# A change to a kernel

A Trainium2 kernel in raw Bass. Each change is traced through the code before it is run; then its result is given, and at the end why.

## The inputs

From the reference program:

~~~python
kernel_name = 'mk_metaformer_d1_conv_nchw768_r4_2f63f2'
_drawn_inputs = setup_inputs
def setup_inputs(seed: int=0):
    np.random.seed(seed)
    _w = jnp.asarray
    def _rec_inputs():
        import jax
        import jax.numpy as jnp
        _gk = jax.random.key(seed)
        x = -0.0002221 + 1 * jax.random.normal(jax.random.fold_in(_gk, 1), (8, 192, 16, 16), jnp.float32)
        return x
    x = _rec_inputs()
    def _L0_conv_setup():
        import jax, jax.numpy as jnp
        import numpy as np
        K = 7
        PAD = K // 2
        EPS = 1e-12
        def _offsets():
            offs = []
            offs += [(i, i) for i in range(K)]
            offs += [(i, K // 2) for i in range(K)]
            offs += [(i, K - 1 - i) for i in range(K)]
            offs += [(K // 2, i) for i in range(K)]
            return offs
        key = jax.random.key(seed)
        k1, k2, k3 = jax.random.split(key, 3)
        B, C, H, W = (8, 192, 16, 16)
        OUT_C = 192
        feature = jax.random.normal(k1, (B, C, H, W), dtype=jnp.float32)
        conv_w = jax.random.normal(k2, (OUT_C, C + 4 * K), dtype=jnp.float32) * 0.02
        conv_b = jax.random.normal(k3, (OUT_C,), dtype=jnp.float32) * 0.02
        return {'feature': feature, 'conv_w': conv_w, 'conv_b': conv_b}
    _L0_conv_all = _L0_conv_setup()
    _L0_conv_in = {k: v for k, v in _L0_conv_all.items() if k in ('conv_w', 'conv_b')}
    del _L0_conv_all
    def _L0_ffn_setup():
        import jax, jax.numpy as jnp
        import numpy as np
        E = 8
        TOP_K = 2
        CAP_RATIO = 1.2
        key = jax.random.key(seed)
        k1, k2, k3, k4 = jax.random.split(key, 4)
        B, L, D, H = (2, 512, 192, 512)
        x = jax.random.normal(k1, (B, L, D), dtype=jnp.float32)
        Wg = jax.random.normal(k2, (D, E), dtype=jnp.float32) * 0.02
        W1 = jax.random.normal(k3, (E, D, 2 * H), dtype=jnp.float32) * 0.02
        W2 = jax.random.normal(k4, (E, H, D), dtype=jnp.float32) * 0.02
        return {'x': x, 'Wg': Wg, 'W1': W1, 'W2': W2}
    _L0_ffn_all = _L0_ffn_setup()
    _L0_ffn_in = {k: v for k, v in _L0_ffn_all.items() if k in ('Wg', 'W1', 'W2')}
    del _L0_ffn_all
    return {'x': x, 'L0_conv_conv_w': _L0_conv_in['conv_w'], 'L0_conv_conv_b': _L0_conv_in['conv_b'], 'L0_ffn_Wg': _L0_ffn_in['Wg'], 'L0_ffn_W1': _L0_ffn_in['W1'], 'L0_ffn_W2': _L0_ffn_in['W2']}
def setup_inputs(seed=0):
    import zlib
    import numpy as np
    out = dict(_drawn_inputs(seed))
    spreads = {}
    factors = {'L0_conv_conv_b': 2.894, 'L0_ffn_Wg': 5.361, 'L0_ffn_W1': 4.639, 'L0_ffn_W2': 4.642}
    for name, (base, spread) in spreads.items():
        noise = np.random.default_rng([zlib.crc32(name.encode()), seed]).standard_normal(out[name].shape)
        drawn = base * np.exp(spread * noise) if base else spread * noise
        out[name] = jnp.asarray(drawn.astype(out[name].dtype))
    for name, factor in factors.items():
        out[name] = (out[name] * factor).astype(out[name].dtype)
    return out
~~~

## The kernel

This version passes the check below. Parts that the changes do not touch are left out, as marked.

~~~python
from contextlib import ExitStack
import numpy as np
import concourse.bass as bass
from concourse import mybir
F32 = mybir.dt.float32
F32R = mybir.dt.float32r
BF16 = mybir.dt.bfloat16
I32 = mybir.dt.int32
U32 = mybir.dt.uint32
ALU = mybir.AluOpType
ACT = mybir.ActivationFunctionType
AX_X = mybir.AxisListType.X
P = 128
IMAGES, C, SIDE = 8, 192, 16
PIXELS = SIDE * SIDE
TOKENS = IMAGES * PIXELS
CB = C - P
TILES = 4
GROUP = TILES * P
GROUPS = TOKENS // GROUP
K = 7
PAD = K // 2
NCORR = 4 * K
REACH = PAD * SIDE + PAD
SPAN = 2 * REACH + 1
WIN = P + 2 * REACH
SKEW = WIN + 1
E, TOPK, H = 8, 2, 512
CAP = int(1.2 * TOKENS / E)
SLOT_TILES = -(-TOPK * CAP // P)
SLOTS = SLOT_TILES * P
USED = TOPK * CAP
CHUNKS = [(0, (USED // 2 + 1) // 2 * 2), ((USED // 2 + 1) // 2 * 2, USED)]
CHUNK = CHUNKS[0][1]
ROW = C + 2
NH = H // P
MISS = float(1 << 20)
LOWEST = -3.0e38
C_IDENT = 0
C_UPPER = C_IDENT + P
C_REV = C_UPPER + P
C_MASK = C_REV + E
C_KOFF = C_MASK + TILES * NCORR
C_TOK = C_KOFF + TILES * TOPK
C_SIGN = C_TOK + GROUPS * TILES
C_SPARE = C_SIGN + SLOT_TILES
C_ALL = C_SPARE + SLOT_TILES
def constants():
    c = np.zeros((P, C_ALL), np.float32)
    p = np.arange(P)
    c[:, C_IDENT:C_IDENT + P] = np.eye(P)
    c[:, C_UPPER:C_UPPER + P] = p[:, None] < p[None, :]
    c[:, C_REV:C_REV + E] = E - np.arange(E)
    offsets = [(i, i) for i in range(K)] + [(i, PAD) for i in range(K)]
    offsets += [(i, K - 1 - i) for i in range(K)] + [(PAD, i) for i in range(K)]
    for t in range(TILES):
        pixel = (t * P + p) % PIXELS
        for n, (r, s) in enumerate(offsets):
            y, x = pixel // SIDE + r - PAD, pixel % SIDE + s - PAD
            c[:, C_MASK + t * NCORR + n] = (y >= 0) & (y < SIDE) & (x >= 0) & (x < SIDE)
        for k in range(TOPK):
            c[:, C_KOFF + t * TOPK + k] = E * SLOTS + k * CAP
    for t in range(GROUPS * TILES):
        c[:, C_TOK + t] = t * P + p
    for t in range(SLOT_TILES):
# ... lines 66 to 77 left out
def metaformer_kernel(nc, x, conv_wt, wg, w1, w2, consts, out):
    gram_dram = nc.dram_tensor("gram_dram", [GROUPS, TILES, P * SKEW], F32, kind="Internal").ap()
    table = nc.dram_tensor("slot_table", [E * SLOTS, ROW], F32, kind="Internal").ap()
    with ExitStack() as ctx:
        def sb(name, shape, dt=F32):
            return ctx.enter_context(nc.sbuf_tensor(name, shape, dt))
        def sem(name):
            return ctx.enter_context(nc.semaphore(name))
        bank = [ctx.enter_context(nc.psum_tensor(f"bank{i}", [P, 512], F32)) for i in range(8)]
        cst = sb("cst", [P, C_ALL])
        ident = cst[:, C_IDENT:C_IDENT + P]
        rev = cst[:, C_REV:C_REV + E]
        mask = cst[:, C_MASK:C_KOFF].rearrange("p (t n) -> p t n", t=TILES)
        koff = cst[:, C_KOFF:C_TOK]
        sign = cst[:, C_SIGN:C_SPARE]
        spare = cst[:, C_SPARE:C_ALL]
        before = sb("before", [P, P], BF16)
        ones = sb("ones", [P, P], BF16)
        eps_c = sb("eps_c", [P, 1])
        eps_t = sb("eps_t", [P, 1])
# ... lines 98 to 101 left out
        empty = sb("empty", [P, SLOT_TILES, ROW])
        def pair(name, shape, dt=F32):
            return [sb(f"{name}{b}", shape, dt) for b in range(2)]
        NT = GROUPS * TILES
        xt = sb("xt", [P, NT, C])
# ... lines 107 to 117 left out
        mv_b = sb("mv_b", [P, NT, 2])
# ... lines 119 to 125 left out
        inv_norm = sb("inv_norm", [P, NT])
        sd_b = sb("sd_b", [P, NT])
        rstd_b = sb("rstd_b", [P, NT])
        row = pair("row", [P, TILES, ROW])
        tt_a = sb("tt_a", [P, GROUP])
        tt_b = sb("tt_b", [CB, GROUP])
        lg = sb("lg", [P, TILES, E])
        lg2 = sb("lg2", [P, TILES, E])
        top = sb("top", [P, TILES, TOPK])
        is_top = sb("is_top", [P, TILES, E])
        ranked = sb("ranked", [P, TILES, E])
        pick = sb("pick", [P, TILES, TOPK])
        onehot = sb("onehot", [P, TILES, TOPK, E], BF16)
        seen = sb("seen", [P, NT + 1, TOPK * E], BF16)
        place_e = sb("place_e", [P, TILES * TOPK, E])
        place = sb("place", [P, TILES * TOPK])
        miss = sb("miss", [P, TILES * TOPK])
        region = sb("region", [P, TILES * TOPK])
# ... lines 144 to 167 left out
        cst_in = sem("cst_in"); conv_in = sem("conv_in"); gate_in = sem("gate_in")
        w_in = [sem(f"w_in{b}") for b in range(2)]
        rows_in = [sem(f"rows_in{b}") for b in range(2)]
        fills = sem("fills"); cst_ready = sem("cst_ready"); before_ready = sem("before_ready"); passed = sem("passed"); v_step = sem("v_step")
# ... lines 172 to 177 left out
        conv_done = sem("conv_done"); x1_ready = sem("x1_ready"); x1_out = sem("x1_out")
        var_b = sem("var_b"); sqrt_b = sem("sqrt_b"); tn_ready = sem("tn_ready")
        t_turned = sem("t_turned"); tt_ready = sem("tt_ready"); logits_done = sem("logits_done")
        choice_ready = sem("choice_ready"); place_done = sem("place_done")
        slot_ready = sem("slot_ready"); table_out = sem("table_out")
        w_hi = sem("w_hi"); w_lo = sem("w_lo"); rows_turned = sem("rows_turned")
        x_hi = sem("x_hi"); x_lo = sem("x_lo"); h_done = sem("h_done")
# ... lines 185 to 189 left out
        SCATTERS = 16 * TILES * TOPK
        W_LOADS = 16 * 4
        HT = NH * 2
# ... lines 193 to 195 left out
                    (raw_2[b][:, :].rearrange("p (k n) -> p k n", k=NH), w_2[b][:, :, 0, :], w_2[b][:, :, 1, :])]
        BLOCKS = [(c, j) for c in range(2) for j in range(NH)]
        FULL = (SLOT_TILES - 1) * P
        SLOTS_IN_TIME = range(-2, GROUPS + 1)
        def valid(g):
            return 0 <= g < GROUPS
        def alone(eng):
            eng.sem_inc(passed, 1)
# ... lines 204 to 210 left out
        def _(sp):
            xv = x.rearrange("(t p) c -> p t c", p=P)
            ov = out[0:TOKENS, :].rearrange("(t p) c -> p t c", p=P)
            sp.dma_start(xt[:, 0:TILES, :], xv[:, 0:TILES, :]).then_inc(x_first, 16)
            sp.dma_start(cst[:, :], consts).then_inc(cst_in, 16)
            sp.dma_start(xt[:, TILES:, :], xv[:, TILES:, :]).then_inc(x_rest, 16)
            sp.dma_start(conv_a[:, :], conv_wt[0:P, :]).then_inc(conv_in, 16)
            sp.dma_start(conv_b[:, :], conv_wt[P:, :]).then_inc(conv_in, 16)
            sp.dma_start(wg_a[:, :], wg[0:P, :]).then_inc(gate_in, 16)
            sp.dma_start(wg_b[:, :], wg[P:, :]).then_inc(gate_in, 16)
            def load_weights(e, b):
                w1e = w1[bass.ds(e, 1), :, :].rearrange("e k n -> (e k) n")
                w2e = w2[bass.ds(e, 1), :, :].rearrange("e (k p) n -> (e p) k n", p=P)
                sp.dma_start(raw_b[b][0:CB, :], w1e[P:C, :]).then_inc(w_in[b], 16)
                sp.dma_start(raw_b[b][CB:P, :], w1e[P:C, :]).then_inc(w_in[b], 16)
                sp.dma_start(raw_a[b][:, :], w1e[0:P, :]).then_inc(w_in[b], 16)
                sp.dma_start(raw_2[b][:, :].rearrange("p (k n) -> p k n", k=NH), w2e).then_inc(w_in[b], 16)
            def load_rows(e, b):
                te = table[bass.ds(e * SLOTS, SLOTS), :].rearrange("(t p) r -> p t r", p=P)
                sp.dma_start(rows[b][:, :, 0:C], te[:, :, 0:C]).then_inc(rows_in[b], 16)
                sp.dma_start(rows[b][:, :, C:], te[:, :, P:]).then_inc(rows_in[b], 16)
            def gram_round(g):
                b, turn = g % 2, g // 2
                for h in range(2):
                    sp.wait_ge(gram_sb, 2 * g + h + 1)
                    sp.dma_start(gram_dram[g, 2 * h:2 * h + 2, 0:P * WIN].rearrange("t (p w) -> p t w", w=WIN),
                                 gram[b][:, 2 * h:2 * h + 2, :]).then_inc(gram_out[b], 16)
                sp.wait_ge(gram_out[b], 32 * (turn + 1))
                if g >= 2:
                    sp.wait_ge(corr_ready, g - 1)
                sp.dma_start(near[b][:, :, :], gram_dram[g, :, :].rearrange("t (p s) -> p t s", s=SKEW)[:, :, 0:SPAN]
                             ).then_inc(near_in[b], 16)
            def store_x1(g):
                sp.wait_ge(x1_ready, g + 1)
                tiles = slice(g * TILES, (g + 1) * TILES)
                sp.dma_start(ov[:, tiles, :], xt[:, tiles, :]).then_inc(x1_out, 16)
            load_weights(0, 0)
            for s in SLOTS_IN_TIME:
                if valid(s + 1):
                    gram_round(s + 1)
                if s == 0:
                    load_weights(1, 1)
                if valid(s):
                    store_x1(s)
            sp.wait_ge(table_out, 16 * E + SCATTERS * GROUPS)
            load_rows(0, 0)
            def expert(e, half, b, first, last):
                if last:
                    return
                if not first:
                    sp.wait_ge(w_hi, 3 * e)
                    sp.wait_ge(w_lo, 3 * e)
                    load_weights(e + 1, 1 - b)
                    sp.wait_ge(added, 16 * SLOT_TILES * e)
                load_rows(e + 1, 1 - b)
            experts(sp, expert)
            sp.wait_ge(x1_out, 16 * GROUPS)
            sp.wait_ge(added, 16 * SLOT_TILES * E)
        @block.gpsimd
        def _(pool):
            G = nc.gpsimd
# ... lines 272 to 277 left out
            G.memset(ones[:, :], 1.0)
            G.memset(seen[:, 0, :], 0.0)
            G.memset(empty[:, :, :], 0.0).then_inc(fills, 1)
            def fill_table():
                pool.wait_ge(cst_in, 16)
                pool.wait_ge(fills, 1)
                G.tensor_copy(empty[:, :, C].bitcast(I32), spare).then_inc(cst_ready, 1)
                pool.wait_ge(cst_ready, 1)
                for e in range(E):
                    pool.dma_start(table[e * SLOTS:(e + 1) * SLOTS, :].rearrange("(t p) r -> p t r", p=P),
                                   empty[:, :, :]).then_inc(table_out, 16)
            def copy_f(g):
                pool.wait_ge(f_ready, g + 1)
                if g >= 2:
                    pool.wait_ge(c_turned, g - 1)
                G.tensor_copy(fc[g % 2][:, :, 0:CB], f[g % 2][:, :, P:C]).then_inc(fc_copied, 1)
            def scatter(g):
                pool.wait_ge(slot_ready, g + 1)
                pool.wait_ge(table_out, 16 * E + SCATTERS * g)
                for t in range(TILES):
                    for k in range(TOPK):
                        n = t * TOPK + k
                        G.indirect_dma_start(
                            out=table, out_offset=bass.IndirectOffsetOnAxis(ap=slot[g % 2][:, n:n + 1], axis=0),
                            in_=row[g % 2][:, t, :], in_offset=None,
                            bounds_check=E * SLOTS - 1, oob_is_err=False).then_inc(table_out, 16)
            def split_lo(e, b):
                for n, (raw, hi, lo) in enumerate(layers(b)):
                    pool.wait_ge(w_hi, 3 * e + n + 1)
                    G.tensor_tensor(lo, raw, hi.bitcast(F32), ALU.subtract).then_inc(w_lo, 1)
            for s in SLOTS_IN_TIME:
                if valid(s + 2):
                    copy_f(s + 2)
                if s == -2:
                    fill_table()
                if s == -1:
                    split_lo(0, 0)
                if valid(s - 1):
                    scatter(s - 1)
            def expert(e, half, b, first, last):
                if not last:
                    split_lo(e + 1, 1 - b)
                for t in range(SLOT_TILES):
                    m = min(P, USED - t * P)
                    pool.wait_ge(y_ready, SLOT_TILES * e + t + 1)
                    if t == 0 and first:
                        pool.wait_ge(x1_out, 16 * GROUPS)
                    if t == 0 and not first:
                        pool.wait_ge(added, 16 * SLOT_TILES * e)
                    alone(pool)
                    nc.gpsimd.indirect_dma_start(
                        out=out, out_offset=bass.IndirectOffsetOnAxis(
                            ap=rows[b][0:m, t, C + CB:C + CB + 1].bitcast(U32), axis=0),
                        in_=y[0:m, t, :], in_offset=None, compute_op=ALU.add).then_inc(added, 16)
            experts(pool, expert)
        @block.scalar
        def _(s):
            def tiles(g):
                return slice(g * TILES, (g + 1) * TILES)
            def deviation(g):
                s.wait_ge(var_a, g + 1)
                nc.scalar.activation(sd_a[:, tiles(g)], mv_a[:, tiles(g), 1], ACT.Sqrt, bias=eps_c[:, :])
                nc.scalar.activation(len_a[:, tiles(g)], mv_a[:, tiles(g), 1], ACT.Sqrt,
                                     scale=float(C)).then_inc(sqrt_a, 1)
            def features(g):
                s.wait_ge(q_ready, g + 1)
                if g >= 2:
                    s.wait_ge(f_turned, g - 1)
                    s.wait_ge(fc_copied, g - 1)
                for t in range(TILES):
                    n = g * TILES + t
                    last = nc.scalar.activation(f[g % 2][:, t, :], xt[:, n, :], ACT.Identity,
                                                bias=shift_a[:, n:n + 1], scale=q_a[:, n:n + 1])
                last.then_inc(f_ready, 1)
            def take_features(g):
                s.wait_ge(f_turned, g + 1)
                if g >= 2:
                    s.wait_ge(conv_done, g - 1)
                nc.scalar.copy(ft_a[g % 2][:, REACH:REACH + GROUP], bank[0][:, :])
                nc.scalar.copy(ft_b[g % 2][:, REACH:REACH + GROUP], bank[1][0:CB, :]).then_inc(ft_ready, 1)
            def take_gram(g):
                if g >= 2:
                    s.wait_ge(gram_out[g % 2], 32 * (g // 2))
                for h in range(2):
                    s.wait_ge(gram_done, 2 * g + h + 1)
                    nc.scalar.copy(gram[g % 2][:, 2 * h:2 * h + 2, :],
                                   bank[2 + h][:, :].rearrange("p (t w) -> p t w", t=2)[:, :, 0:WIN]).then_inc(gram_sb, 1)
            def take_corr(g):
                s.wait_ge(c_turned, g + 1)
                nc.scalar.copy(ct[:, :], bank[4][0:CB + NCORR + 1, :]).then_inc(ct_ready, 1)
            def deviation_b(g):
                s.wait_ge(var_b, g + 1)
                nc.scalar.activation(sd_b[:, tiles(g)], mv_b[:, tiles(g), 1], ACT.Sqrt,
                                     bias=eps_t[:, :]).then_inc(sqrt_b, 1)
            def take_tokens(g):
                s.wait_ge(t_turned, g + 1)
                nc.scalar.copy(tt_a[:, :], bank[7][:, :])
                nc.scalar.copy(tt_b[:, :], bank[4][0:CB, :]).then_inc(tt_ready, 1)
            def split_hi(half, b, which):
                raw, hi, _ = layers(b)[which]
                if which == 0:
                    s.wait_ge(w_in[b], W_LOADS * (half + 1))
                nc.scalar.copy(hi, raw).then_inc(w_hi, 1)
            s.wait_ge(fills, 1)
            for at in SLOTS_IN_TIME:
                if valid(at - 1):
                    take_tokens(at - 1)
                if valid(at + 1):
                    take_gram(at + 1)
                if valid(at + 2):
                    deviation(at + 2)
                if valid(at):
                    take_corr(at)
                if valid(at + 2):
                    features(at + 2)
                    take_features(at + 2)
                if at == -1:
                    for which in range(3):
                        split_hi(0, 0, which)
                if valid(at):
                    deviation_b(at)
            def slots_hi(e, go):
                s.wait_ge(rows_turned, 2 * e + go + 1)
                if go == 0:
                    nc.scalar.copy(xh_a[:, 0:FULL], bank[6][:, :]).then_inc(x_hi, 1)
                    nc.scalar.copy(x_b[:, 0:FULL], bank[7][:, :]).then_inc(x_hi, 1)
                else:
                    nc.scalar.copy(xh_a[:, FULL:USED], bank[6][:, 0:USED - FULL]).then_inc(x_hi, 1)
                    nc.scalar.copy(x_b[:, FULL:USED], bank[6][:, P:P + USED - FULL]).then_inc(x_hi, 1)
            slots_hi(0, 0)
            slots_hi(0, 1)
            def expert(e, half, b, first, last):
                s.wait_ge(arg_ready, e + 1)
                nc.scalar.activation(th[:, :], arg[:, :], ACT.Tanh, scale=0.5).then_inc(th_ready, 1)
                def hidden_hi(n):
                    c, j = BLOCKS[n]
# ... lines 414 to 447 left out
        def _(v):
            V = nc.vector
            step = Count(0)
            def tiles(g):
                return slice(g * TILES, (g + 1) * TILES)
            def then(ins):
                ins.then_inc(v_step, step.up())
                v.wait_ge(v_step, step.now)
            def stats(g):
                v.wait_ge(x_first if g == 0 else x_rest, 16)
                for t in range(g * TILES, (g + 1) * TILES):
                    last = V.bn_stats(stat_a[:, t, :], xt[:, t, :])
                then(last)
                for t in range(g * TILES, (g + 1) * TILES):
                    last = V.bn_aggr(mv_a[:, t, :], stat_a[:, t, :])
                last.then_inc(var_a, 1)
            def scales(g):
                n = tiles(g)
                v.wait_ge(sqrt_a, g + 1)
                then(V.reciprocal(rstd_a[:, n], sd_a[:, n]))
                then(V.tensor_tensor(nrm_a[:, n], len_a[:, n], rstd_a[:, n], ALU.mult))
                then(V.tensor_scalar(norm[:, n], nrm_a[:, n], 1e-12, None, ALU.max))
                then(V.reciprocal(inv_norm[:, n], norm[:, n]))
                then(V.tensor_tensor(q_a[:, n], rstd_a[:, n], inv_norm[:, n], ALU.mult))
                V.scalar_tensor_tensor(out=shift_a[:, n], in0=mv_a[:, n, 0], scalar=-1.0, in1=q_a[:, n],
                                       op0=ALU.mult, op1=ALU.mult).then_inc(q_ready, 1)
            def correlations(g):
                b = g % 2
                v.wait_ge(near_in[b], 16 * (g // 2 + 1))
                for n, (start, pitch) in enumerate([(0, SIDE + 1), (PAD, SIDE),
                                                    (2 * PAD, SIDE - 1), (PAD * SIDE, 1)]):
                    last = V.tensor_tensor(picked[:, :, n * K:(n + 1) * K],
                                           near[b][:, :, start:start + (K - 1) * pitch + 1:pitch],
                                           mask[:, :, n * K:(n + 1) * K], ALU.mult)
                if g >= 2:
                    v.wait_ge(c_turned, g - 1)
                V.tensor_copy(fc[b][:, :, CB + NCORR:], inv_norm[:, tiles(g)].unsqueeze(2))
                then(last)
                V.tensor_tensor(fc[b][:, :, CB:CB + NCORR], picked[:, :, :],
                                inv_norm[:, tiles(g)].unsqueeze(2).broadcast_to([P, TILES, NCORR]),
                                ALU.mult).then_inc(corr_ready, 1)
            def residual(g):
                b = g % 2
                v.wait_ge(conv_done, g + 1)
                for t in range(TILES):
                    n = g * TILES + t
                    last = V.scalar_tensor_tensor(out=xt[:, n, :], in0=bank[5 + t // 2][:, 256 * (t % 2):256 * (t % 2) + C],
                                                  scalar=norm[:, n:n + 1], in1=xt[:, n, :],
                                                  op0=ALU.mult, op1=ALU.add)
                last.then_inc(x1_ready, 1)
                v.wait_ge(x1_ready, g + 1)
                for n in range(g * TILES, (g + 1) * TILES):
                    last = V.bn_stats(stat_b[:, n, :], xt[:, n, :])
                then(last)
                for n in range(g * TILES, (g + 1) * TILES):
                    last = V.bn_aggr(mv_b[:, n, :], stat_b[:, n, :])
                last.then_inc(var_b, 1)
                v.wait_ge(sqrt_b, g + 1)
                then(V.reciprocal(rstd_b[:, tiles(g)], sd_b[:, tiles(g)]))
                if g >= 2:
                    v.wait_ge(table_out, 16 * E + SCATTERS * (g - 1))
                V.tensor_copy(row[b][:, :, C].bitcast(I32), cst[:, C_TOK + g * TILES:C_TOK + (g + 1) * TILES])
                for t in range(TILES):
                    n = g * TILES + t
                    last = V.tensor_scalar(row[b][:, t, 0:C], xt[:, n, :], mv_b[:, n, 0:1], rstd_b[:, n:n + 1],
                                           ALU.subtract, ALU.mult)
                last.then_inc(tn_ready, 1)
            def choose(g):
                v.wait_ge(logits_done, g + 1)
                then(V.tensor_copy(lg[:, :, :], bank[7][:, 0:TILES * E].rearrange("p (t e) -> p t e", t=TILES)))
                src = lg
                for k in range(TOPK):
                    then(V.tensor_reduce(top[:, :, k:k + 1], src[:, :, :], AX_X, ALU.max))
                    then(V.tensor_tensor(is_top[:, :, :], src[:, :, :], top[:, :, k:k + 1].broadcast_to([P, TILES, E]),
                                         ALU.is_equal))
                    then(V.tensor_tensor(ranked[:, :, :], is_top[:, :, :], rev.unsqueeze(1).broadcast_to([P, TILES, E]),
                                         ALU.mult))
                    then(V.tensor_reduce(pick[:, :, k:k + 1], ranked[:, :, :], AX_X, ALU.max))
                    then(V.tensor_tensor(onehot[:, :, k, :], ranked[:, :, :],
                                         pick[:, :, k:k + 1].broadcast_to([P, TILES, E]), ALU.is_equal))
                    if k == 0:
                        then(V.scalar_tensor_tensor(out=lg2[:, :, :], in0=onehot[:, :, 0, :], scalar=LOWEST,
                                                    in1=lg[:, :, :], op0=ALU.mult, op1=ALU.add))
                        src = lg2
                for t in range(TILES):
                    n = g * TILES + t
                    V.tensor_tensor(seen[:, n + 1, :], seen[:, n, :],
                                    onehot[:, t, :, :].rearrange("p k e -> p (k e)"), ALU.add).then_inc(choice_ready, 1)
                    if t == 0:
                        V.tensor_tensor(row[g % 2][:, :, C + 1], top[:, :, 1], top[:, :, 0], ALU.subtract)
                    if t == 1:
                        V.scalar_tensor_tensor(out=region[:, :], in0=pick[:, :, :].rearrange("p t k -> p (t k)"),
                                               scalar=-float(SLOTS), in1=koff, op0=ALU.mult, op1=ALU.add)
                    v.wait_ge(choice_ready, n + 1)
            def find_slots(g):
                v.wait_ge(place_done, g + 1)
                then(V.tensor_tensor(place_e[:, :, :],
                                     bank[7][:, 2 * P:2 * P + TILES * TOPK * E].rearrange("p (n e) -> p n e", e=E),
                                     onehot[:, :, :, :].rearrange("p t k e -> p (t k) e"), ALU.mult))
                then(V.tensor_reduce(place[:, :], place_e[:, :, :], AX_X, ALU.add))
                V.tensor_scalar(miss[:, :], place[:, :], float(CAP), MISS, ALU.is_ge, ALU.mult)
                then(V.tensor_tensor(slot_f[:, :], place[:, :], region[:, :], ALU.add))
                V.tensor_tensor(slot[g % 2][:, :], slot_f[:, :], miss[:, :], ALU.add).then_inc(slot_ready, 1)
            for s in SLOTS_IN_TIME:
                if valid(s):
                    correlations(s)
                if valid(s + 2):
                    stats(s + 2)
                    scales(s + 2)
                if s == -1:
                    v.wait_ge(fills, 1)
                    v.wait_ge(cst_in, 16)
                    V.tensor_copy(before[:, :], cst[:, C_UPPER:C_UPPER + P]).then_inc(before_ready, 1)
                if valid(s - 1):
                    choose(s - 1)
                if valid(s):
                    residual(s)
                if valid(s - 1):
                    find_slots(s - 1)
            def slots_lo(e, go):
                a, z = (0, FULL) if go == 0 else (FULL, USED)
                src_b = bank[7] if go == 0 else bank[6]
                off_b = 0 if go == 0 else P
                v.wait_ge(x_hi, 4 * e + 2 * go + 1 + go)
                V.tensor_tensor(xl_a[:, a:z], bank[6][:, 0:z - a], xh_a[:, a:z].bitcast(F32),
                                ALU.subtract).then_inc(x_lo, 1)
                v.wait_ge(x_hi, 4 * e + 2 * go + 2)
                V.tensor_tensor(x_b[CB:P, a:z], src_b[CB:P, off_b:off_b + z - a], x_b[CB:P, a:z].bitcast(F32),
                                ALU.subtract).then_inc(x_lo, 1)
            slots_lo(0, 0)
            slots_lo(0, 1)
            def expert(e, half, b, first, last):
                v.wait_ge(rows_in[b], 32 * (half + 1))
                V.tensor_tensor(arg[:, :], rows[b][:, :, C + CB + 1], sign, ALU.mult).then_inc(arg_ready, 1)
                v.wait_ge(th_ready, e + 1)
                V.tensor_scalar(wt[b][:, :], th[:, :], 0.5, 0.5, ALU.mult, ALU.add).then_inc(wt_ready, 1)
                def hidden_lo(n):
                    c, j = BLOCKS[n]
                    lo, hi = CHUNKS[c]
                    v.wait_ge(a_hi, HT * e + n + 1)
                    V.tensor_tensor(al[:, j, lo:hi], act[n % 3][:, 0:hi - lo], ah[:, j, lo:hi].bitcast(F32),
                                    ALU.subtract).then_inc(a_lo, 1)
                for n, (c, j) in enumerate(BLOCKS):
                    lo, hi = CHUNKS[c]
# ... lines 592 to 594 left out
                    V.tensor_tensor(act[n % 3][:, 0:hi - lo], bank[2 * (n % 2)][:, 0:hi - lo],
                                    sil[n % 2][:, 0:hi - lo], ALU.mult).then_inc(act_ready, 1)
                    if n >= 1:
                        hidden_lo(n - 1)
# ... lines 599 to 620 left out
        def _(pe):
            T = nc.tensor
            def turn_f(g):
                pe.wait_ge(f_ready, g + 1)
                for t in range(TILES):
                    T.transpose(bank[0][:, t * P:(t + 1) * P], f[g % 2][:, t, 0:P], ident)
                    last = T.transpose(bank[1][0:CB, t * P:(t + 1) * P], f[g % 2][:, t, P:C], ident)
                last.then_inc(f_turned, 1)
            def grams(g):
                pe.wait_ge(ft_ready, g + 1)
                if g >= 1:
                    pe.wait_ge(gram_sb, 2 * g)
                fa, fb = ft_a[g % 2], ft_b[g % 2]
                for t in range(TILES):
                    o = bank[2 + t // 2][:, 256 * (t % 2):256 * (t % 2) + WIN]
                    own = slice(REACH + t * P, REACH + (t + 1) * P)
                    win = slice(t * P, t * P + WIN)
                    T.matmul(o, fa[:, own], fa[:, win], start=True, stop=False)
                    last = T.matmul(o, fb[:, own], fb[:, win], start=False, stop=True)
                    if t % 2:
                        last.then_inc(gram_done, 1)
            def turn_corr(g):
                pe.wait_ge(fc_copied, g + 1)
                pe.wait_ge(corr_ready, g + 1)
                for t in range(TILES):
                    last = T.transpose(bank[4][0:CB + NCORR + 1, t * P:(t + 1) * P], fc[g % 2][:, t, :], ident)
                last.then_inc(c_turned, 1)
            def conv(g):
                if g == 0:
                    pe.wait_ge(conv_in, 32)
                pe.wait_ge(ct_ready, g + 1)
                for t in range(TILES):
                    o = bank[5 + t // 2][:, 256 * (t % 2):256 * (t % 2) + C]
                    T.matmul(o, ft_a[g % 2][:, REACH + t * P:REACH + (t + 1) * P], conv_a[:, :], start=True, stop=False)
                    last = T.matmul(o, ct[:, t * P:(t + 1) * P], conv_b[:, :], start=False, stop=True)
                last.then_inc(conv_done, 1)
            def turn_tokens(g):
                pe.wait_ge(tn_ready, g + 1)
                if g >= 1:
                    pe.wait_ge(slot_ready, g)
                for t in range(TILES):
                    T.transpose(bank[7][:, t * P:(t + 1) * P], row[g % 2][:, t, 0:P], ident)
                    last = T.transpose(bank[4][0:CB, t * P:(t + 1) * P], row[g % 2][:, t, P:C], ident)
                last.then_inc(t_turned, 1)
            def logits(g):
                if g == 0:
                    pe.wait_ge(gate_in, 32)
                pe.wait_ge(tt_ready, g + 1)
                for t in range(TILES):
                    o = bank[7][:, t * E:(t + 1) * E]
                    T.matmul(o, tt_a[:, t * P:(t + 1) * P], wg_a[:, :], start=True, stop=False)
                    last = T.matmul(o, tt_b[:, t * P:(t + 1) * P], wg_b[:, :], start=False, stop=True)
                last.then_inc(logits_done, 1)
            def places(g):
                if g == 0:
                    pe.wait_ge(before_ready, 1)
                pe.wait_ge(choice_ready, TILES * (g + 1))
                o = bank[7][:, 2 * P:2 * P + TILES * TOPK * E]
                T.matmul(o, before[:, :], onehot[:, :, :, :].rearrange("p t k e -> p (t k e)"), start=True, stop=False)
                T.matmul(o, ones[:, :], seen[:, g * TILES:(g + 1) * TILES, :].rearrange("p t n -> p (t n)"),
                         start=False, stop=True).then_inc(place_done, 1)
            pe.wait_ge(cst_in, 16)
            for s in SLOTS_IN_TIME:
                if valid(s - 1):
                    turn_tokens(s - 1)
                if valid(s + 1):
                    grams(s + 1)
                if valid(s - 1):
                    logits(s - 1)
                if valid(s):
                    turn_corr(s)
                    conv(s)
                if valid(s + 2):
                    turn_f(s + 2)
                if valid(s - 1):
                    places(s - 1)
            def turn_rows(e, half, b, go):
                if go == 0:
                    pe.wait_ge(rows_in[b], 32 * (half + 1))
                    for t in range(SLOT_TILES - 1):
                        T.transpose(bank[6][:, t * P:(t + 1) * P], rows[b][:, t, 0:P], ident)
                        last = T.transpose(bank[7][:, t * P:(t + 1) * P], rows[b][:, t, P:P + 2 * CB], ident)
                else:
                    pe.wait_ge(x_lo, 4 * e + 1)
                    T.transpose(bank[6][:, 0:P], rows[b][:, SLOT_TILES - 1, 0:P], ident)
                    last = T.transpose(bank[6][:, P:2 * P], rows[b][:, SLOT_TILES - 1, P:P + 2 * CB], ident)
                last.then_inc(rows_turned, 1)
            turn_rows(0, 0, 0, 0)
            turn_rows(0, 0, 0, 1)
            def expert(e, half, b, first, last):
                pe.wait_ge(w_hi, 3 * e + 3)
                pe.wait_ge(w_lo, 3 * e + 3)
                pe.wait_ge(x_lo, 4 * e + 4)
                for n, (c, j) in enumerate(BLOCKS):
                    lo, hi = CHUNKS[c]
                    if n >= 2 or not first:
                        pe.wait_ge(act_ready, HT * e + n - 1)
                    for half_h in range(2):
                        o = bank[2 * (n % 2) + half_h][:, 0:hi - lo]
# ... lines 720 to 748 left out
def kernel(x, L0_conv_conv_w, L0_conv_conv_b, L0_ffn_Wg, L0_ffn_W1, L0_ffn_W2):
# ... lines 750 to 760 left out
    args = [nc.dram_tensor(n, a.shape, mybir.dt.from_np(a.dtype), kind="ExternalInput").ap() for n, a in arrays.items()]
    out = nc.dram_tensor("out", (TOKENS + SLOTS, C), F32, kind="ExternalOutput").ap()
# ... lines 763 to 767 left out
~~~

## The check

Each version is built for the chip and then run in the instruction-level simulator with its race detector on. The run must end, and the outputs must be finite and agree with the reference within bounds. A version can fail by a data race, a semaphore race, a deadlock, NaN or inf, wrong values, a read of memory that it has not written, or a refusal by the build. The simulator fills memory that was never written with NaN and refuses most reads of bytes that still belong to an earlier tile.

## Change 1, to the kernel above

~~~diff
--- before.py
+++ after.py
@@ -38,8 +38,8 @@
 LOWEST = -3.0e38
 C_IDENT = 0
 C_UPPER = C_IDENT + P
-C_REV = C_UPPER + P
-C_MASK = C_REV + E
+C_IOTA = C_UPPER + P
+C_MASK = C_IOTA + E
 C_KOFF = C_MASK + TILES * NCORR
 C_TOK = C_KOFF + TILES * TOPK
 C_SIGN = C_TOK + GROUPS * TILES
@@ -50,7 +50,7 @@
     p = np.arange(P)
     c[:, C_IDENT:C_IDENT + P] = np.eye(P)
     c[:, C_UPPER:C_UPPER + P] = p[:, None] < p[None, :]
-    c[:, C_REV:C_REV + E] = E - np.arange(E)
+    c[:, C_IOTA:C_IOTA + E] = np.arange(E)
     offsets = [(i, i) for i in range(K)] + [(i, PAD) for i in range(K)]
     offsets += [(i, K - 1 - i) for i in range(K)] + [(PAD, i) for i in range(K)]
     for t in range(TILES):
@@ -59,7 +59,7 @@
             y, x = pixel // SIDE + r - PAD, pixel % SIDE + s - PAD
             c[:, C_MASK + t * NCORR + n] = (y >= 0) & (y < SIDE) & (x >= 0) & (x < SIDE)
         for k in range(TOPK):
-            c[:, C_KOFF + t * TOPK + k] = E * SLOTS + k * CAP
+            c[:, C_KOFF + t * TOPK + k] = k * CAP
     for t in range(GROUPS * TILES):
         c[:, C_TOK + t] = t * P + p
     for t in range(SLOT_TILES):
@@ -86,7 +86,7 @@
         bank = [ctx.enter_context(nc.psum_tensor(f"bank{i}", [P, 512], F32)) for i in range(8)]
         cst = sb("cst", [P, C_ALL])
         ident = cst[:, C_IDENT:C_IDENT + P]
-        rev = cst[:, C_REV:C_REV + E]
+        iota = cst[:, C_IOTA:C_IOTA + E]
         mask = cst[:, C_MASK:C_KOFF].rearrange("p (t n) -> p t n", t=TILES)
         koff = cst[:, C_KOFF:C_TOK]
         sign = cst[:, C_SIGN:C_SPARE]
@@ -126,17 +126,17 @@
         inv_norm = sb("inv_norm", [P, NT])
         sd_b = sb("sd_b", [P, NT])
         rstd_b = sb("rstd_b", [P, NT])
+        shift_b = sb("shift_b", [P, NT])
+        warm = sb("warm", [P, 1])
         row = pair("row", [P, TILES, ROW])
         tt_a = sb("tt_a", [P, GROUP])
         tt_b = sb("tt_b", [CB, GROUP])
-        lg = sb("lg", [P, TILES, E])
-        lg2 = sb("lg2", [P, TILES, E])
-        top = sb("top", [P, TILES, TOPK])
-        is_top = sb("is_top", [P, TILES, E])
-        ranked = sb("ranked", [P, TILES, E])
+        top = sb("top", [P, TILES, 8])
+        top_e = sb("top_e", [P, TILES, 8], U32)
         pick = sb("pick", [P, TILES, TOPK])
         onehot = sb("onehot", [P, TILES, TOPK, E], BF16)
-        seen = sb("seen", [P, NT + 1, TOPK * E], BF16)
+        seen = sb("seen", [P, GROUPS, TOPK * E], BF16)
+        chosen = sb("chosen", [P, TOPK * E])
         place_e = sb("place_e", [P, TILES * TOPK, E])
         place = sb("place", [P, TILES * TOPK])
         miss = sb("miss", [P, TILES * TOPK])
@@ -178,7 +178,7 @@
         conv_done = sem("conv_done"); x1_ready = sem("x1_ready"); x1_out = sem("x1_out")
         var_b = sem("var_b"); sqrt_b = sem("sqrt_b"); tn_ready = sem("tn_ready")
         t_turned = sem("t_turned"); tt_ready = sem("tt_ready"); logits_done = sem("logits_done")
-        choice_ready = sem("choice_ready"); place_done = sem("place_done")
+        choice_ready = sem("choice_ready"); place_done = sem("place_done"); tn_half = sem("tn_half"); seen_ready = sem("seen_ready"); shift_ready = sem("shift_ready")
         slot_ready = sem("slot_ready"); table_out = sem("table_out")
         w_hi = sem("w_hi"); w_lo = sem("w_lo"); rows_turned = sem("rows_turned")
         x_hi = sem("x_hi"); x_lo = sem("x_lo"); h_done = sem("h_done")
@@ -196,7 +196,7 @@
                     (raw_2[b][:, :].rearrange("p (k n) -> p k n", k=NH), w_2[b][:, :, 0, :], w_2[b][:, :, 1, :])]
         BLOCKS = [(c, j) for c in range(2) for j in range(NH)]
         FULL = (SLOT_TILES - 1) * P
-        SLOTS_IN_TIME = range(-2, GROUPS + 1)
+        SLOTS_IN_TIME = range(GROUPS + 3)
         def valid(g):
             return 0 <= g < GROUPS
         def alone(eng):
@@ -244,14 +244,13 @@
                 sp.wait_ge(x1_ready, g + 1)
                 tiles = slice(g * TILES, (g + 1) * TILES)
                 sp.dma_start(ov[:, tiles, :], xt[:, tiles, :]).then_inc(x1_out, 16)
-            load_weights(0, 0)
             for s in SLOTS_IN_TIME:
-                if valid(s + 1):
-                    gram_round(s + 1)
-                if s == 0:
-                    load_weights(1, 1)
-                if valid(s):
-                    store_x1(s)
+                if valid(s - 1):
+                    gram_round(s - 1)
+                if s in (2, 4):
+                    load_weights(s // 2 - 1, s // 2 - 1)
+                if valid(s - 2):
+                    store_x1(s - 2)
             sp.wait_ge(table_out, 16 * E + SCATTERS * GROUPS)
             load_rows(0, 0)
             def expert(e, half, b, first, last):
@@ -278,12 +277,14 @@
             G.memset(ones[:, :], 1.0)
             G.memset(seen[:, 0, :], 0.0)
             G.memset(empty[:, :, :], 0.0).then_inc(fills, 1)
-            def fill_table():
-                pool.wait_ge(cst_in, 16)
-                pool.wait_ge(fills, 1)
-                G.tensor_copy(empty[:, :, C].bitcast(I32), spare).then_inc(cst_ready, 1)
-                pool.wait_ge(cst_ready, 1)
-                for e in range(E):
+            EARLY = 5
+            def fill_table(first, last):
+                if first == 0:
+                    pool.wait_ge(cst_in, 16)
+                    pool.wait_ge(fills, 1)
+                    G.tensor_copy(empty[:, :, C].bitcast(I32), spare).then_inc(cst_ready, 1)
+                    pool.wait_ge(cst_ready, 1)
+                for e in range(first, last):
                     pool.dma_start(table[e * SLOTS:(e + 1) * SLOTS, :].rearrange("(t p) r -> p t r", p=P),
                                    empty[:, :, :]).then_inc(table_out, 16)
             def copy_f(g):
@@ -306,14 +307,15 @@
                     pool.wait_ge(w_hi, 3 * e + n + 1)
                     G.tensor_tensor(lo, raw, hi.bitcast(F32), ALU.subtract).then_inc(w_lo, 1)
             for s in SLOTS_IN_TIME:
-                if valid(s + 2):
-                    copy_f(s + 2)
-                if s == -2:
-                    fill_table()
-                if s == -1:
-                    split_lo(0, 0)
-                if valid(s - 1):
-                    scatter(s - 1)
+                if s == 0:
+                    fill_table(0, EARLY)
+                if valid(s):
+                    copy_f(s)
+                if s == 2:
+                    fill_table(EARLY, E)
+                if valid(s - 3):
+                    scatter(s - 3)
+            split_lo(0, 0)
             def expert(e, half, b, first, last):
                 if not last:
                     split_lo(e + 1, 1 - b)
@@ -369,6 +371,15 @@
                 s.wait_ge(var_b, g + 1)
                 nc.scalar.activation(sd_b[:, tiles(g)], mv_b[:, tiles(g), 1], ACT.Sqrt,
                                      bias=eps_t[:, :]).then_inc(sqrt_b, 1)
+            def normed(g):
+                s.wait_ge(shift_ready, g + 1)
+                if g >= 2:
+                    s.wait_ge(table_out, 16 * E + SCATTERS * (g - 1))
+                for t in range(TILES // 2, TILES):
+                    n = g * TILES + t
+                    last = nc.scalar.activation(row[g % 2][:, t, 0:C], xt[:, n, :], ACT.Identity,
+                                                bias=shift_b[:, n:n + 1], scale=rstd_b[:, n:n + 1])
+                last.then_inc(tn_half, 1)
             def take_tokens(g):
                 s.wait_ge(t_turned, g + 1)
                 nc.scalar.copy(tt_a[:, :], bank[7][:, :])
@@ -379,23 +390,25 @@
                     s.wait_ge(w_in[b], W_LOADS * (half + 1))
                 nc.scalar.copy(hi, raw).then_inc(w_hi, 1)
             s.wait_ge(fills, 1)
+            nc.scalar.activation(warm[:, :], eps_t[:, :], ACT.Sqrt)
             for at in SLOTS_IN_TIME:
+                if valid(at):
+                    deviation(at)
+                if valid(at - 2):
+                    take_corr(at - 2)
                 if valid(at - 1):
-                    take_tokens(at - 1)
-                if valid(at + 1):
-                    take_gram(at + 1)
-                if valid(at + 2):
-                    deviation(at + 2)
+                    take_gram(at - 1)
                 if valid(at):
-                    take_corr(at)
-                if valid(at + 2):
-                    features(at + 2)
-                    take_features(at + 2)
-                if at == -1:
+                    features(at)
+                    take_features(at)
+                if at == 4:
                     for which in range(3):
                         split_hi(0, 0, which)
-                if valid(at):
-                    deviation_b(at)
+                if valid(at - 2):
+                    deviation_b(at - 2)
+                    normed(at - 2)
+                    take_tokens(at - 2)
+            nc.scalar.activation(warm[:, :], eps_t[:, :], ACT.Silu)
             def slots_hi(e, go):
                 s.wait_ge(rows_turned, 2 * e + go + 1)
                 if go == 0:
@@ -502,43 +515,41 @@
                 for n in range(g * TILES, (g + 1) * TILES):
                     last = V.bn_aggr(mv_b[:, n, :], stat_b[:, n, :])
                 last.then_inc(var_b, 1)
+            def normed(g):
+                b = g % 2
                 v.wait_ge(sqrt_b, g + 1)
                 then(V.reciprocal(rstd_b[:, tiles(g)], sd_b[:, tiles(g)]))
+                V.scalar_tensor_tensor(out=shift_b[:, tiles(g)], in0=mv_b[:, tiles(g), 0], scalar=-1.0,
+                                       in1=rstd_b[:, tiles(g)], op0=ALU.mult, op1=ALU.mult).then_inc(shift_ready, 1)
                 if g >= 2:
                     v.wait_ge(table_out, 16 * E + SCATTERS * (g - 1))
                 V.tensor_copy(row[b][:, :, C].bitcast(I32), cst[:, C_TOK + g * TILES:C_TOK + (g + 1) * TILES])
-                for t in range(TILES):
+                for t in range(TILES // 2):
                     n = g * TILES + t
                     last = V.tensor_scalar(row[b][:, t, 0:C], xt[:, n, :], mv_b[:, n, 0:1], rstd_b[:, n:n + 1],
                                            ALU.subtract, ALU.mult)
                 last.then_inc(tn_ready, 1)
             def choose(g):
                 v.wait_ge(logits_done, g + 1)
-                then(V.tensor_copy(lg[:, :, :], bank[7][:, 0:TILES * E].rearrange("p (t e) -> p t e", t=TILES)))
-                src = lg
-                for k in range(TOPK):
-                    then(V.tensor_reduce(top[:, :, k:k + 1], src[:, :, :], AX_X, ALU.max))
-                    then(V.tensor_tensor(is_top[:, :, :], src[:, :, :], top[:, :, k:k + 1].broadcast_to([P, TILES, E]),
-                                         ALU.is_equal))
-                    then(V.tensor_tensor(ranked[:, :, :], is_top[:, :, :], rev.unsqueeze(1).broadcast_to([P, TILES, E]),
-                                         ALU.mult))
-                    then(V.tensor_reduce(pick[:, :, k:k + 1], ranked[:, :, :], AX_X, ALU.max))
-                    then(V.tensor_tensor(onehot[:, :, k, :], ranked[:, :, :],
-                                         pick[:, :, k:k + 1].broadcast_to([P, TILES, E]), ALU.is_equal))
-                    if k == 0:
-                        then(V.scalar_tensor_tensor(out=lg2[:, :, :], in0=onehot[:, :, 0, :], scalar=LOWEST,
-                                                    in1=lg[:, :, :], op0=ALU.mult, op1=ALU.add))
-                        src = lg2
-                for t in range(TILES):
-                    n = g * TILES + t
-                    V.tensor_tensor(seen[:, n + 1, :], seen[:, n, :],
-                                    onehot[:, t, :, :].rearrange("p k e -> p (k e)"), ALU.add).then_inc(choice_ready, 1)
-                    if t == 0:
-                        V.tensor_tensor(row[g % 2][:, :, C + 1], top[:, :, 1], top[:, :, 0], ALU.subtract)
-                    if t == 1:
-                        V.scalar_tensor_tensor(out=region[:, :], in0=pick[:, :, :].rearrange("p t k -> p (t k)"),
-                                               scalar=-float(SLOTS), in1=koff, op0=ALU.mult, op1=ALU.add)
-                    v.wait_ge(choice_ready, n + 1)
+                for t in range(TILES):
+                    last = V.max(top[:, t, :], bank[7][:, t * E:(t + 1) * E])
+                then(last)
+                for t in range(TILES):
+                    last = V.max_index(top_e[:, t, :], top[:, t, :], bank[7][:, t * E:(t + 1) * E])
+                then(last)
+                then(V.tensor_copy(pick[:, :, :], top_e[:, :, 0:TOPK]))
+                V.tensor_tensor(onehot[:, :, :, :].rearrange("p t k e -> p (t k) e"),
+                                iota.unsqueeze(1).broadcast_to([P, TILES * TOPK, E]),
+                                pick[:, :, :].rearrange("p t k -> p (t k)").unsqueeze(2).broadcast_to([P, TILES * TOPK, E]),
+                                ALU.is_equal).then_inc(choice_ready, 1)
+                V.tensor_tensor(row[g % 2][:, :, C + 1], top[:, :, 1], top[:, :, 0], ALU.subtract)
+                V.scalar_tensor_tensor(out=region[:, :], in0=pick[:, :, :].rearrange("p t k -> p (t k)"),
+                                       scalar=float(SLOTS), in1=koff, op0=ALU.mult, op1=ALU.add)
+                if g + 1 < GROUPS:
+                    v.wait_ge(choice_ready, g + 1)
+                    then(V.tensor_reduce(chosen[:, :], onehot[:, :, :, :].rearrange("p t k e -> p (k e) t"),
+                                         AX_X, ALU.add))
+                    V.tensor_tensor(seen[:, g + 1, :], seen[:, g, :], chosen[:, :], ALU.add).then_inc(seen_ready, 1)
             def find_slots(g):
                 v.wait_ge(place_done, g + 1)
                 then(V.tensor_tensor(place_e[:, :, :],
@@ -550,20 +561,23 @@
                 V.tensor_tensor(slot[g % 2][:, :], slot_f[:, :], miss[:, :], ALU.add).then_inc(slot_ready, 1)
             for s in SLOTS_IN_TIME:
                 if valid(s):
-                    correlations(s)
-                if valid(s + 2):
-                    stats(s + 2)
-                    scales(s + 2)
-                if s == -1:
+                    stats(s)
+                if valid(s - 2):
+                    correlations(s - 2)
+                if valid(s):
+                    scales(s)
+                if s == 0:
                     v.wait_ge(fills, 1)
                     v.wait_ge(cst_in, 16)
                     V.tensor_copy(before[:, :], cst[:, C_UPPER:C_UPPER + P]).then_inc(before_ready, 1)
-                if valid(s - 1):
-                    choose(s - 1)
-                if valid(s):
-                    residual(s)
-                if valid(s - 1):
-                    find_slots(s - 1)
+                if valid(s - 3):
+                    choose(s - 3)
+                if valid(s - 2):
+                    residual(s - 2)
+                if valid(s - 3):
+                    find_slots(s - 3)
+                if valid(s - 2):
+                    normed(s - 2)
             def slots_lo(e, go):
                 a, z = (0, FULL) if go == 0 else (FULL, USED)
                 src_b = bank[7] if go == 0 else bank[6]
@@ -656,6 +670,7 @@
                 last.then_inc(conv_done, 1)
             def turn_tokens(g):
                 pe.wait_ge(tn_ready, g + 1)
+                pe.wait_ge(tn_half, g + 1)
                 if g >= 1:
                     pe.wait_ge(slot_ready, g)
                 for t in range(TILES):
@@ -674,26 +689,33 @@
             def places(g):
                 if g == 0:
                     pe.wait_ge(before_ready, 1)
-                pe.wait_ge(choice_ready, TILES * (g + 1))
+                pe.wait_ge(choice_ready, g + 1)
                 o = bank[7][:, 2 * P:2 * P + TILES * TOPK * E]
-                T.matmul(o, before[:, :], onehot[:, :, :, :].rearrange("p t k e -> p (t k e)"), start=True, stop=False)
-                T.matmul(o, ones[:, :], seen[:, g * TILES:(g + 1) * TILES, :].rearrange("p t n -> p (t n)"),
+                picks = onehot[:, :, :, :].rearrange("p t k e -> p (t k e)")
+                T.matmul(o, before[:, :], picks, start=True, stop=False)
+                for d in range(1, TILES):
+                    n = d * TOPK * E
+                    T.matmul(o[:, n:], ones[:, :], picks[:, 0:TILES * TOPK * E - n], start=False, stop=False,
+                             skip_group_check=True)
+                if g >= 1:
+                    pe.wait_ge(seen_ready, g)
+                T.matmul(o, ones[:, :], seen[:, g, :].unsqueeze(1).broadcast_to([P, TILES, TOPK * E]),
                          start=False, stop=True).then_inc(place_done, 1)
             pe.wait_ge(cst_in, 16)
             for s in SLOTS_IN_TIME:
-                if valid(s - 1):
-                    turn_tokens(s - 1)
-                if valid(s + 1):
-                    grams(s + 1)
-                if valid(s - 1):
-                    logits(s - 1)
+                if valid(s - 2):
+                    turn_corr(s - 2)
+                if valid(s - 3):
+                    logits(s - 3)
+                if valid(s - 2):
+                    conv(s - 2)
+                if valid(s - 3):
+                    places(s - 3)
                 if valid(s):
-                    turn_corr(s)
-                    conv(s)
-                if valid(s + 2):
-                    turn_f(s + 2)
-                if valid(s - 1):
-                    places(s - 1)
+                    turn_f(s)
+                    grams(s)
+                if valid(s - 2):
+                    turn_tokens(s - 2)
             def turn_rows(e, half, b, go):
                 if go == 0:
                     pe.wait_ge(rows_in[b], 32 * (half + 1))
~~~

### Trace

1. Hunks in order.
- `C_REV`/`rev` become `C_IOTA`/`iota` (0..7); `koff` becomes `k * CAP`.
- Buffers: adds `shift_b`, `warm`, `top_e`, `chosen`; `top` is 8 wide; `seen` shrinks to [P,4,16]; `lg`, `lg2`, `is_top`, `ranked` go.
- Semaphores `tn_half`, `seen_ready`, `shift_ready` added.
- `SLOTS_IN_TIME` becomes range(7), with GROUPS = 2048/512 = 4; every engine's offsets change.
- SP: weights load at s=2 and s=4.
- Pool: `fill_table` is split 0..5 and 5..8; `split_lo(0, 0)` moves after the loop.
- ACT: `normed` writes tiles 2..3 of `row`; `take_tokens` moves to the end of the slot; two `warm` activations.
- Vector: `normed` leaves `residual`; `choose` uses `max`/`max_index` on bank[7]; the loop is reordered.
- PE: `turn_tokens` waits on `tn_half`; `places` has partial sums; the loop is reordered, touching banks 0 to 7.

2. Selection arithmetic. Old region: (8-e)·(-SLOTS)+8·SLOTS+k·CAP = e·SLOTS+k·CAP. New region: pick = e, times SLOTS, plus k·CAP; the same. `iota` against `pick` gives the same onehot. `top[:, :, 1] - top[:, :, 0]` remains second minus first, since `max` gives descending values. Each bank[7] row read is 8 wide. Vector may read PSUM, each instruction has one PSUM tensor input, and SBUF outputs are U32 and fp32. The U32 index is converted by `tensor_copy` to fp32 `pick`. Legal and equal in value.

3. Do the new prefix sums count correctly? `picks` is 64 columns, order t,k,e. For d=1, o[:,16:] receives picks[0:48]; for d=2, o[:,32:] receives picks[0:32]; for d=3, o[:,48:] receives picks[0:16]. Tile 3 thus collects tiles 2, 1 and 0. Only the first matmul has `start=True`, so its columns' written bits are set and the rest add, as the Trainium skill's PSUM rule states. `seen[:, g, :]` broadcast over four tiles adds earlier groups. `seen[0]` is memset by Pool before `fills`; `before_ready` follows Vector's `fills` wait. `seen[g]` for g≥1 is covered by `pe.wait_ge(seen_ready, g)`, with counts 1, 2, 3 from choose(0..2). Counts agree.

4. onehot and `seen` lifetimes: choose(g+1) overwrites onehot only after find_slots(g), which waits `place_done` ≥ g+1. Region is written before the `then` steps in find_slots that precede its reader. These are ordered.

5. Row halves. ACT `normed` waits `shift_ready`; `rstd_b` was completed by `then`, `shift_b` by that increment. Both writers wait table_out ≥ 128+SCATTERS·(g-1), meaning scatter(g-2) has finished. scatter(g) waits for the full previous count, so later scatters cannot supply the value. PE waits `tn_ready` and `tn_half`. Covered.

6. The table fill: five fills plus three add up to 16·8 before scatter(0) at Pool slot 3, which waits for 16·E. Pool's copy into `empty` was waited through `cst_ready` before the first fill. Nothing is missing there.

7. PE reorder, bank 0/1: turn_f(s) follows grams(s-1), which waited `ft_ready` ≥ s, so take_features(s-1) has read. Banks 2/3: grams(g) waits gram_sb 2g. Banks 5/6: conv(g) follows ct_ready, c_turned, corr_ready(g), and Vector issues correlations(g) after residual(g-1), whose `x1_ready` it waited. All three hold.

8. In the loop over `SLOTS_IN_TIME`, bank 4 has two users. turn_corr(g) writes `bank[4][0:CB + NCORR + 1, ...]`, read by ACT take_corr(g). turn_tokens(g) writes `bank[4][0:CB, ...]`, read by ACT take_tokens(g): `nc.scalar.copy(tt_b[:, :], bank[4][0:CB, :])`, then `tt_ready`. What keeps turn_corr(g+1) behind that copy?
Before the change, PE slot s ran turn_tokens(s-1), grams(s+1), logits(s-1), turn_corr(s). logits(s-1) waits `tt_ready` ≥ s, so the following turn_corr was held by PE's order. The new slot runs `turn_corr(s - 2)` first, then `logits(s - 3)`. For s=3: turn_corr(1) precedes logits(0), the only PE wait on `tt_ready` 1.

9. An indirect order may remain through turn_corr(1)'s own waits.
- `fc_copied` ≥ 2: Pool copy_f(1), slot 1, after ACT features(1) in ACT slot 1. take_tokens(0) is the end of ACT slot 2. No order.
- `corr_ready` ≥ 2: Vector correlations(1), slot 3, after stats(3) (`x_rest`) and normed(0) in slot 2. normed(0) waits `sqrt_b` ≥ 1, from deviation_b(0), which ACT issues before normed(0) and take_tokens(0). No order.
- correlations(1) also waits near_in[1] from gram_round(1), which waits gram_sb ≥ 4, from take_gram(1) in ACT slot 2, again before take_tokens(0). SP's intervening store_x1 is after gram_round(1).
- Vector's wait on `sqrt_a` ≥ 4, from deviation(3) in ACT slot 3, would follow take_tokens(0), but `scales(3)` stands after `correlations(1)` in the new loop.
- PE's earlier work, turn_tokens(0), waits tn_ready 1, tn_half 1; grams(2) waits ft_ready 3, gram_sb 4. take_features(2) is in ACT slot 2 before take_tokens(0). No order.

So PE may issue turn_corr(1) directly after turn_tokens(0), while ACT reads bank[4]. The same holds for turn_corr(2) against take_tokens(1), and turn_corr(3) against take_tokens(2). The accesses share bank and quadrants 0 and 1, a collision the Trainium skill's PSUM page describes, or an overwrite of `tt_b`'s source.

10. The opposite direction, turn_tokens(g) over take_corr(g): conv(g) waited `ct_ready` ≥ g+1 earlier in the slot. Ordered. Bank 7: turn_tokens(g) waits slot_ready ≥ g, after find_slots(g-1); logits waits tt_ready. Ordered.

11. Deadlock trace, slot 3: Vector stats(3), correlations(1), scales(3) needs ACT deviation(3), which follows take_tokens(0), which needs turn_tokens(0) in PE slot 2. choose(0) needs logits(0); residual(1) needs conv(1), after take_corr(1). find_slots(0) needs places(0). Slot 6 has only logits(3), places(3), scatter(3). Weights: split_hi at ACT slot 4 waits SP's slot-2 load; split_lo(0) follows. No cycle.

12. Weighing: the arithmetic and waits of the new selection hold. The moved turn_corr loses the only `tt_ready` protection of bank[4]. Timing might put the short ACT copy before Vector finishes stats and correlations, but no semaphore requires it, and the detector should report an unordered PE write against an ACT read. The forecast is a data race on PSUM, first at turn_corr(1) against take_tokens(0).

Verdict before the run: it fails with a data race (chance of passing: 7 in 100).

### Result

The version failed with a data race.

~~~text
PsumBankConflict: PSUM bank conflict (core 0): Activation READ(bank4) and the earlier PE WRITE(bank4) both use PSUM bank 4, partitions 0-31, and nothing orders them: the earlier instruction is PE instruction #72 and engine Activation is only synchronized with PE instructions through #68.
Prior Instruction I-1807 :  PE Matmult out=[dt.float32@bank4_set+384:[[512, 93], [1, 128]]] in=[dt.float32@cst_set:[[410, 128], [1, 128]], dt.float32@fc1_set+279:[[372, 128], [1, 93]]] start_tensor_calc=True stop_tensor_calc=True is_transpose=True tile_size=(128, 128) tile_position=(0, 0)  update:S[c_turned]++1
Current Instruction I-578 : ACT TensorCopy out=[dt.float32@tt_b_set:[[512, 64], [1, 512]]] in=[dt.float32@bank4_set:[[512, 64], [1, 512]]]  update:S[tt_ready]++1
~~~

## Trying a fix

Steps 8 and 9 found it: the message pairs PE's write of bank4+384 from fc1, the t=3 transpose of turn_corr(1) by issue order, with the Activation copy bank4 to tt_b that increments tt_ready. PE must wait for that copy in turn_corr itself, which keeps the new slot order.

~~~diff
--- before.py
+++ after.py
@@ -657,4 +657,6 @@
                 pe.wait_ge(fc_copied, g + 1)
                 pe.wait_ge(corr_ready, g + 1)
+                if g >= 1:
+                    pe.wait_ge(tt_ready, g)
                 for t in range(TILES):
                     last = T.transpose(bank[4][0:CB + NCORR + 1, t * P:(t + 1) * P], fc[g % 2][:, t, :], ident)
~~~

tt_ready reaches g only after take_tokens(g-1) has read bank 4, so turn_corr(g) can no longer overwrite it. No cycle appears: that copy needs turn_tokens(g-1), issued one PE slot earlier, and ACT reaches it before take_corr(g). The counts 1, 2, 3 match one increment per group. Banks 0 to 3 and 5 to 7 recount as ordered. What remains is a second fault hidden by the first, in the new selection or a left-out line. Chance of passing: 87 in 100.

The patched version passed the check.

The run confirms the wait and its counts in the simulator; the patched version was not run on a chip. The patch cures the fault: for g = 1, 2 and 3 the transposes of `turn_corr(g)` follow the copy out of bank 4, so it gives up only an overlap that was illegal. The second fault that the forecast allowed for did not show. `logits(3)` still needs its own `tt_ready` wait, since no `turn_corr(4)` exists.

## Why change 1 failed

Two engines that use one PSUM bank and quadrant need an order between them; the message applies that rule, and the Trainium skill's PSUM page agrees. Before the change, `logits(s - 1)` stood ahead of `turn_corr(s)` in PE's queue. A chip would be harmed if the accesses overlap, by a collision, or if the write lands first, by the next group's feature columns `P:C` in `tt_b`; not run on a chip.

The trace in hindsight. The forecast before the first run was right. Steps 8 and 9 decided it, and both hold: the first found the missing protection, the second found no indirect order to replace it.

Step 11 is false where it says "Slot 6 has only logits(3), places(3), scatter(3)": Vector also runs `choose(3)` and `find_slots(3)` there, since `valid(s - 3)` holds at s = 6. The conclusion of no cycle is unaffected.

Step 12's doubt that timing might put the ACT copy first is settled for the simulator, which lists the PE write as the earlier instruction. The pass of the patched version also settles, for the check, the selection arithmetic, partial sums and waits of steps 2 to 7.

To carry over. When a software-pipelined loop is reordered, check every buffer that is written again, above all a PSUM bank that several stages write: a wait that stood in one stage may have guarded a later stage's overwrite by issue order alone, so list what each moved stage relied on before it.
